# A change to a kernel

A Trainium2 kernel in raw Bass. Each change is traced through the code before it is run; then its result is given, and at the end why.

## The inputs

From the reference program:

~~~python
kernel_name = 'mk_seq_preln_d1_jaxref_r2_e58ca8'
~~~

The reference program's inputs, by name, type and shape:

~~~text
L0_attn_x: float32 [16, 1024, 512]
L0_attn_A_log: float32 [512, 16]
L0_attn_D: float32 [512]
L0_attn_x_proj_w: float32 [96, 512]
L0_attn_dt_proj_w: float32 [512, 64]
L0_attn_dt_proj_b: float32 [512]
L0_ffn_attention_mask: float32 [4, 1, 2048, 2048]
L0_ffn_position_ids: int32 [4, 2048]
L0_ffn_router_w: float32 [512, 1]
L0_ffn_router_b: float32 [1]
L0_ffn_wq: float32 [512, 512]
L0_ffn_wk: float32 [512, 512]
L0_ffn_wv: float32 [512, 512]
L0_ffn_wo: float32 [512, 512]
L0_ffn_w1: float32 [512, 2048]
L0_ffn_w2: float32 [2048, 512]
L0_ffn_ln1: float32 [512]
L0_ffn_ln2: float32 [512]
~~~

## The kernel

This version passes the check below. Parts that the changes do not touch are left out, as marked.

~~~python
from contextlib import ExitStack
import numpy as np
import concourse.bass as bass
from concourse import mybir
ALU = mybir.AluOpType
ACT = mybir.ActivationFunctionType
F32 = mybir.dt.float32
BF16 = mybir.dt.bfloat16
I32 = mybir.dt.int32
U32 = mybir.dt.uint32
AX = mybir.AxisListType
P = 128
EPS = 1e-5
B, L, D, N, R = 16, 1024, 512, 16, 64
CH = 32
NT = P // CH
CHUNKS = D // CH
GROUPS = N // NT
TILES = CHUNKS * GROUPS
TC = L // P
KD = D // P
HALF = 512
# ... lines 23 to 54 left out
LN2 = 7
# ... lines 56 to 59 left out
def psum_places():
    freed, user, place, before = [0, 1, 2], {2: (0, 0, "dx")}, {(0, 0, "dx"): 2}, {}
    for b in range(4):
        par = b % 2
        for c in range(CHUNKS):
            for use in (0, 1, 2, 3, "dx"):
# ... lines 66 to 71 left out
                assert place.setdefault(key, spot) == spot
                if spot in user:
                    was = user[spot]
                    before[key] = (was[0] - at[0], *was[1:])
                user[spot] = at
    return place, before
PLACE, BEFORE = psum_places()
# ... lines 79 to 85 stand in the diff
        def ps(name, shape, dt=F32):
            return ctx.enter_context(nc.psum_tensor(name, shape, dt))
        def sem(name):
            return semaphores.enter_context(nc.semaphore(name))
        place = ps("place", [P, 3, L])
        ps_y = ps("ps_y", [P, HALF])
        aux = ps("aux", [P, HALF])
        ident = sb("ident", [P, P])
        nsum = sb("nsum", [P, CH])
        xproj = sb("xproj", [P, KD, R + 2 * N])
        dtw = sb("dtw", [R, D])
        dtb = sb("dtb", [P, KD])
        dcol = sb("dcol", [P, KD])
        dskip = sb("dskip", [P, KD, P])
        a_neg = sb("a_neg", [P, CHUNKS * GROUPS])
        rw = sb("rw", [P, D])
        rb = sb("rb", [P, 1])
        xr = sb("xr", [P, 2, TC, D])
        xh = sb("xh", [P, 2, D])
        xhT = sb("xhT", [P, 3, 2, L])
        xpT = sb("xpT", [P, L])
        te = sb("te", [P, L])
        tu = sb("tu", [P, L])
        delT = sb("delT", [P, KD, L])
        dxT = sb("dxT", [P, KD, L])
        bmat = sb("bmat", [P, GROUPS, L])
# ... lines 112 to 118 stand in the diff
        r2 = sb("r2", [P, 9, TC])
        m1 = sb("m1", [P, 3, TC])
        m2 = sb("m2", [P, 3, TC])
        inp = sb("inp", [P, GROUPS, L])
        hid = sb("hid", [P, GROUPS, L])
        ch = sb("ch", [P, GROUPS, L])
        ysb = sb("ysb", [P, 2 * P])
        delr = sb("delr", [P, 2, L])
        dxr = sb("dxr", [P, 2, L])
        consts_in = sem("consts_in")
# ... lines 129 to 135 stand in the diff
        del_rep = [sem("del_rep_even"), sem("del_rep_odd")]
        dx_rep = [sem("dx_rep_even"), sem("dx_rep_odd")]
        repeating = sem("repeating")
        refining = sem("refining")
# ... lines 140 to 144 left out
        hid_ready = sem("hid_ready")
# ... lines 146 to 149 left out
        y_added = sem("y_added")
# ... lines 151 to 156 left out
        ln1 = sem("ln1")
        ln1_act = sem("ln1_act")
        ln2 = sem("ln2")
        ln2_act = sem("ln2_act")
        xh_ready = sem("xh_ready")
        eps_ready = sem("eps_ready")
        dx_made = [sem(f"dx_made_{k}") for k in range(KD)]
        pool_input = sem("pool_input")
        dskip_ready = sem("dskip_ready")
# ... lines 166 to 173 stand in the diff
        def inputs(b, c, g):
            return b * (TILES - len(OWN_AT)) + c * GROUPS + g - sum(p < c for p in OWN_AT)
        def pool_inputs(b, c):
# ... lines 177 to 179 left out
        def batches(body):
            for b in range(nb_run):
                body(b, b % 2)
        def is_last(b):
            return isinstance(b, int) and b == nb_run - 1
        block = ctx.enter_context(nc.Block())
        @block.sync
        def _(sp):
            HT = TC // 2
            def load_x(b, par, h):
                if has(b, 2):
                    sp.wait_ge(out_done[h], b * 16 - 16)
# ... lines 192 to 194 left out
            def store_x1(b, par):
                sp.wait_ge(y_added, b * CHUNKS + CHUNKS)
                sp.dma_start(x1_dram[b].rearrange("(t p) d -> p t d", p=P), xr[:, par]).then_inc(x1_out, 16)
            def store_out(b, par, h):
                sp.wait_ge(out_made, b * TC + (h + 1) * HT)
                sp.dma_start(out[b].rearrange("(t p) d -> p t d", p=P)[:, h * HT:(h + 1) * HT],
                             xr[:, par, h * HT:(h + 1) * HT]).then_inc(out_done[h], 16)
            def repeat(b, c):
                k, r = c // NT, CH * (c % NT)
                if r == 0:
                    sp.wait_ge(dx_made[k], b + 1)
                    sp.sem_inc(repeating, 1)
                if has(b, 1) or c >= 2:
                    sp.wait_ge(dx_ready, b * CHUNKS + c - 1)
                    if c >= 2 and c - 2 in OWN_AT:
                        sp.sem_inc(repeating, 1)
                        sp.wait_ge(pool_input, pool_inputs(b, c - 2))
                    elif c < 2 and c - 2 + CHUNKS in OWN_AT:
                        sp.sem_inc(repeating, 1)
                        sp.wait_ge(pool_input, pool_inputs(b - 1, c - 2 + CHUNKS))
                for n in range(NT):
                    sp.dma_start(dxr[n * CH:(n + 1) * CH, c % 2], dxT[r:r + CH, k]).then_inc(dx_rep[c % 2], 16)
                if has(b, 1) or c >= 2:
                    sp.wait_ge(decay_ready, tile(b, c - 1, 0))
                for n in range(NT):
                    sp.dma_start(delr[n * CH:(n + 1) * CH, c % 2], delT[r:r + CH, k]).then_inc(del_rep[c % 2], 16)
            def store_bc(b):
                sp.wait_ge(aux_emptied, b * NUSE + TC + 2)
                sp.sem_inc(repeating, 1)
                if has(b, 1):
                    for s in b_in + c_in:
                        sp.wait_ge(s, b * 16 * NT)
                sp.dma_start(bc_dram, xpT[R:R + 2 * N]).then_inc(bc_out, 16)
            def spread(b, g, which):
                if g == 0 and which == 0:
                    sp.wait_ge(bc_out, b * 16 + 16)
                    sp.sem_inc(repeating, 1)
                if has(b, 1):
                    if which == 0 and g == OWN and CHUNKS - 1 in OWN_AT:
                        sp.wait_ge(pool_input, pool_inputs(b - 1, CHUNKS - 1))
                    elif which == 0:
                        sp.wait_ge(inp_ready, inputs(b - 1, CHUNKS - 1, g) + 1)
                    else:
                        sp.wait_ge(ch_ready, tile(b - 1, CHUNKS - 1, g) + 1)
# ... lines 239 to 245 left out
            for dst, src in ((ident[:], ident_c), (nsum[:], nsum_c), (xproj[:], w_xproj), (dtw[:], w_dt),
                             (dtb[:], dt_b), (dcol[:], D_col), (a_neg[:], A_log), (rw[:], router_w),
                             (rb[:], router_b)):
                sp.dma_start(dst, src).then_inc(consts_in, 16)
# ... lines 250 to 256 left out
            def body(b, par):
                final = is_last(b)
                for c in range(CHUNKS):
# ... lines 260 to 264 left out
                    elif not final:
# ... lines 266 to 277 left out
                    if c == CHUNKS - 2:
                        for g in range(GROUPS):
                            spread(b + 1, g, 0)
                    if c == CHUNKS - 1:
                        for g in range(2, GROUPS):
# ... lines 283 to 294 stand in the diff
        def _(pe):
            def aux_free(b, key):
                u = USE[key]
                if has(b, 1) or u > 0:
                    pe.wait_ge(aux_emptied, b * NUSE + u)
            def turn_xhat(b, t):
                aux_free(b, ("xhat", t))
                pe.wait_ge(xh_ready, b * TC + t + 1)
                for k in range(KD):
                    last = pe.transpose(aux[:, k * P:(k + 1) * P], xh[:, t % 2, k * P:(k + 1) * P], ident[:])
                last.then_inc(aux_full, 1)
            def project(b, par, h, ks=range(KD)):
                if 0 in ks:
                    aux_free(b, ("proj", h))
                for k in ks:
                    last = pe.matmul(aux[0:R + 2 * N, :], xproj[:, k, :],
                                     xhT[:, xhat_slot(k, par)[0], xhat_slot(k, par)[1], h * HALF:(h + 1) * HALF],
# ... lines 312 to 330 left out
            def sum_states(b, par, c, g):
                if g == 0 and (has(b, 1) or c > 0):
                    pe.wait_ge(y_added, b * CHUNKS + c)
# ... lines 334 to 390 left out
                                if PROJECT[h][k] == (c, g):
                                    project(b + 1, 1 - par, h, (k,))
            batches(body)
# ... lines 394 to 400 stand in the diff
                act.wait_ge(aux_full, b * NUSE + USE[key] + 1)
            def normalise(b, par, t):
                if t == 0:
                    act.wait_ge(ln1, b * LN1 + LN1)
                if t >= 2:
                    act.wait_ge(aux_full, b * NUSE + t - 1)
                elif has(b, 1):
                    act.wait_ge(aux_full, b * NUSE - NUSE + TC - 1 + t)
                nc.scalar.activation(xh[:, t % 2, :], xr[:, par, t, :], ACT.Identity, scale=r1[:, 4, t:t + 1],
# ... lines 410 to 427 left out
            def z_half(b, k, h):
# ... lines 429 to 438 left out
                nc.scalar.activation(te[:, half], aux[:], ACT.Abs, bias=dtb[:, k:k + 1]).then_inc(z_act, 1)
                nc.scalar.activation(dxT[:, k, half], aux[:], ACT.Relu, bias=dtb[:, k:k + 1])\
                    .then_inc(aux_emptied, 1)
            def exp_log(b, k, parts=(0, 1, 2)):
                n = b * KD * ZACT + k * ZACT
                if 0 in parts:
                    act.wait_ge(z_act, n + 2)
                    nc.scalar.activation(te[:], te[:], ACT.Exp, scale=-1.0).then_inc(z_act, 1)
                if 1 in parts:
# ... lines 448 to 450 left out
                    nc.scalar.activation(tu[:], te[:], ACT.Identity, bias=1.0).then_inc(z_act, 1)
                    nc.scalar.activation(delT[:, k, :], te[:], ACT.Ln, bias=1.0).then_inc(z_act, 1)
# ... lines 453 to 455 left out
            def copy_step(b, k, h):
                aux_filled(b, ("s", k, h))
                nc.scalar.activation(delT[:, k, h * HALF:(h + 1) * HALF], aux[:], ACT.Copy).then_inc(aux_emptied, 1)
# ... lines 459 to 472 stand in the diff
                        nc.scalar.activation(m[:, 1, :], m[:, 0, :], ACT.Copy, scale=-1.0 / D).then_inc(chain_act, 1)
                    else:
                        t = i - 9
                        nc.scalar.activation(squares[:, norm, i % 2], xr[:, par, t, :], ACT.Square,
                                             bias=m[:, 1, t:t + 1], accum_out=m[:, 2, t:t + 1])\
                            .then_inc(chain_act, 1)
            def ln1_sums(b, par, steps):
                if 0 in steps:
                    for h in range(2):
                        act.wait_ge(x_in[par][h], (b - par) * 8 + 16)
                    if has(b, 1):
                        act.wait_ge(ln1, b * LN1)
                sums(b, par, steps, 0, m1, ln1_act)
                if 16 in steps:
                    rstd(b, ln1_act, r1, m1)
            def ln2_sums(b, par, steps):
                if 0 in steps:
                    act.wait_ge(y_added, b * CHUNKS + CHUNKS)
# ... lines 491 to 497 stand in the diff
                n = b * LN_ACT + 17
                act.wait_ge(chain_act, n)
                nc.scalar.activation(r[:, 0, :], m[:, 2, :], ACT.Identity, scale=1.0 / D, bias=eps[:])\
                    .then_inc(chain_act, 1)
                act.wait_ge(chain_act, n + 1)
                nc.scalar.activation(r[:, 1, :], r[:, 0, :], ACT.Ln).then_inc(chain_act, 1)
                act.wait_ge(chain_act, n + 2)
                nc.scalar.activation(r[:, 2, :], r[:, 1, :], ACT.Exp, scale=-0.5).then_inc(chain_act, 1)
            def make_out(b, par, t):
                if t % 4 == 0:
                    act.wait_ge(ln2, b * LN2 + LN2 - 1)
                    act.wait_ge(router_sum, b * TC + t + 4)
                    act.wait_ge(x1_out, b * 16 + 16)
                nc.scalar.activation(xr[:, par, t, :], xr[:, par, t, :], ACT.Identity, scale=r2[:, 7, t:t + 1],
                                     bias=r2[:, 6, t:t + 1]).then_inc(out_made, 1)
            def place_free(b, par, c, use):
# ... lines 514 to 516 left out
                if was == "dx":
                    act.wait_ge(inp_ready, inputs(b + back, was_c, 0) + GROUPS - (was_c in OWN_AT))
                else:
                    act.wait_ge(hid_ready, tile(b + back, was_c, was) + 1)
# ... lines 521 to 527 left out
            def copy_dx(b, par, c):
                act.wait_ge(dx_rep[c % 2], (b * (CHUNKS // 2) + c // 2 + 1) * 16 * NT)
                place_free(b, par, c, "dx")
                nc.scalar.activation(place[:, PLACE[par, c, "dx"], :], dxr[:, c % 2, :], ACT.Copy).then_inc(dx_ready, 1)
            def copy_y(b, c):
                act.wait_ge(ch_summed, tile(b, c, GROUPS - 1) + 1)
# ... lines 534 to 536 left out
            def copy_x1(b, par, c):
# ... lines 538 to 540 left out
                nc.scalar.activation(xr[:, par, :, c * CH:(c + 1) * CH].rearrange("p (q t) d -> p t q d", t=2),
                                     ps_y[:, 2 * P:4 * P].rearrange("p (t q d) -> p t q d", t=2, q=4),
                                     ACT.Copy).then_inc(y_added, 1)
# ... lines 544 to 638 left out
        def _(dve):
            def make_input(b, par, c, g):
# ... lines 641 to 644 left out
                if has(b, 1) or c > 0:
                    dve.wait_ge(hid_ready, tile(b, c, g) - GROUPS + 1)
                nc.vector.tensor_tensor(inp[:, g, :], place[:, PLACE[par, c, "dx"], :], bmat[:, g, :], ALU.mult).then_inc(inp_ready, 1)
            def scan(b, par, c, g):
# ... lines 649 to 653 left out
                if has(b, 1) or c > 0:
                    dve.wait_ge(ch_ready, tile(b, c, g) - GROUPS + 1)
                nc.vector.tensor_tensor_scan(hid[:, g, :], place[:, PLACE[par, c, g], :], inp[:, g, :],
                                             0.0, ALU.mult, ALU.add).then_inc(hid_ready, 1)
            def router(b, par, h):
                if h == 0:
# ... lines 660 to 662 left out
                    dve.wait_ge(ln2_act, b * LN_ACT + 9)
# ... lines 664 to 671 left out
            for k in range(KD):
                nc.vector.tensor_scalar(dskip[:, k, :], ident[:], dcol[:, k:k + 1], None, ALU.mult)\
                    .then_inc(dskip_ready, 1)
            for g in range(GROUPS):
                make_input(0, 0, 0, g)
            def body(b, par):
                final = is_last(b)
                other = 1 - par
                for c in range(CHUNKS):
                    for g in range(GROUPS):
# ... lines 682 to 684 left out
                    for g in range(GROUPS):
                        if g == OWN and (c + 1) % CHUNKS in OWN_AT:
                            continue
                        if c < CHUNKS - 1:
                            make_input(b, par, c + 1, g)
# ... lines 690 to 700 stand in the diff
                pool.wait_ge(chain_act, b * LN_ACT + LN_ACT)
                n = b * per
                nc.gpsimd.tensor_tensor(r[:, 3, :], r[:, 2, :], r[:, 2, :], ALU.mult).then_inc(chain, 1)
# ... lines 704 to 706 left out
                pool.sem_inc(refining, 1)
                nc.gpsimd.tensor_scalar(r[:, 3, :], r[:, 5, :], -0.5, 1.5, ALU.mult, ALU.add).then_inc(chain, 1)
# ... lines 709 to 712 left out
            def ln1_finish(b):
                if has(b, 1):
                    pool.wait_ge(xh_ready, b * TC)
                newton(b, m1, r1, ln1, ln1_act, LN1)
            def ln2_finish(b):
# ... lines 718 to 720 left out
                pool.sem_inc(refining, 1)
                nc.gpsimd.tensor_scalar(r2[:, 7, :], r2[:, 4, :], 1.0, None, ALU.add).then_inc(ln2, 1)
            def route(b):
                pool.wait_ge(router_sum, b * TC + TC)
                nc.gpsimd.tensor_tensor(r2[:, 3, :], r2[:, 8, :], r2[:, 4, :], ALU.mult).then_inc(ln2, 1)
                pool.wait_ge(ln2, b * LN2 + LN2)
                pool.sem_inc(refining, 1)
                nc.gpsimd.tensor_tensor(wcol[:, bass.ds(b * TC, TC)], r2[:, 3, :], rb[:].to_broadcast([P, TC]),
                                        ALU.add).then_inc(wcol_ready, 1)
            def make_input(b, c):
                pool.wait_ge(dx_rep[c % 2], (b * (CHUNKS // 2) + c // 2 + 1) * 16 * NT)
                pool.wait_ge(hid_ready, tile(b, c, 0))
                nc.gpsimd.tensor_tensor(inp[:, OWN, :], dxr[:, c % 2, :], bmat[:, OWN, :], ALU.mult)\
                    .then_inc(pool_input, 1)
            def delta(b, par, k, step):
                n = b * 2 * 3 + k * 3
                if step == 0:
                    pool.wait_ge(z_act, b * KD * ZACT + k * ZACT + ZACT)
                    nc.gpsimd.tensor_tensor(tu[:], tu[:], te[:], ALU.add).then_inc(delta_step, 1)
                elif step == 1:
                    pool.wait_ge(delta_step, n + 1)
                    nc.gpsimd.tensor_tensor(delT[:, k, :], delT[:, k, :], tu[:], ALU.add).then_inc(delta_step, 1)
# ... lines 743 to 755 left out
            def body(b, par):
                final = is_last(b)
                for c in range(CHUNKS):
                    for g in range(GROUPS):
                        pool.wait_ge(hid_ready, tile(b, c, g) + 1)
                        if c == 0:
                            pool.wait_ge(c_in[g], (b + 1) * 16 * NT)
                        if has(b, 1) or c > 0:
                            pool.wait_ge(ch_summed, tile(b, c, g) - GROUPS + 1)
                        nc.gpsimd.tensor_tensor(ch[:, g, :], hid[:, g, :], cmat[:, g, :],
                                                ALU.mult).then_inc(ch_ready, 1)
                        if (c, g) in DELTA:
# ... lines 768 to 770 left out
                            elif not final:
# ... lines 772 to 781 left out
            for k, steps in ((0, 4), (1, 3)):
                for step in range(steps):
                    delta(0, 0, k, step)
# ... lines 785 to 791 stand in the diff
BM, SM = 4, 2048
LOWEST = -3.0e38
MAGIC = 12582912.0
# ... lines 795 to 798 left out
BANK_USES = {
    "t0": ["up0", "up2", "gT0", "gT2", "hnT", "v"],
    "t1": ["h2T", "up1", "up3", "gT1", "gT3"],
    "m0": ["q", "qT", "mask", "o"],
    "m1": ["k", "kT", "down", "attn"],
# ... lines 804 to 806 left out
def use_number(i, use):
    bank = BANK_OF[use]
    uses = BANK_USES[bank]
    ahead = len(AHEAD) if bank == "t0" else 0
    if isinstance(i, int) and i == -1:
        return AHEAD.index(use)
    if isinstance(i, int) and i == 0:
        return ahead + [u for u in uses if u not in MLP].index(use)
    skipped = sum(u in MLP for u in uses)
# ... lines 816 to 822 stand in the diff
            return ctx.enter_context(nc.sbuf_tensor(name, shape, dt))
        def sem(name):
            return semaphores.enter_context(nc.semaphore(name))
        banks = {name: ctx.enter_context(nc.psum_tensor(f"ps_{name}", [P, n, HALF], F32))
                 for name, n in (("s", 4), ("t0", 1), ("t1", 1), ("m0", 1), ("m1", 1))}
        one = {name: banks[name][:, 0, :] for name in ("t0", "t1", "m0", "m1")}
        ident = sb("identf", [P, P])
        token = sb("token", [P, TC])
        batch = sb("batch", [B, 3])
        inv = sb("inv", [P, HD // 2])
        w_qkv = sb("w_qkv", [P, 3, KD, D])
# ... lines 834 to 838 left out
        top = sb("top", [B, K])
        topi = sb("topi", [B, K], U32)
        rows_f = sb("rows_f", [B, 5, K])
# ... lines 842 to 844 left out
        idx_bc = sb("idx_bc", [P, B, K])
# ... lines 846 to 864 left out
        msel = sb("msel", [P, K])
        prob = sb("prob", [P, H, K])
# ... lines 867 to 874 left out
        wts = act_up[0:B].rearrange("p (e t) -> p e t", e=2)
# ... lines 876 to 878 left out
        sq2 = sb("sq2", [P, D], BF16)
        st = sb("st", [P, 6])
        v1 = sb("v1", [P, 2, 24])
# ... lines 882 to 888 stand in the diff
        cols_done = sem("cols_done")
        idxbc_full = sem("idxbc_full")
        pos_first = sem("pos_first")
        pos_in = sem("pos_in")
        angle = sem("angle")
        full = {b: sem(f"full_{b}") for b in banks}
        free = {b: sem(f"free_{b}") for b in banks}
# ... lines 896 to 899 left out
        norm = sem("norm")
# ... lines 901 to 915 left out
        def steps(eng, body):
# ... lines 917 to 934 left out
        def filled(eng, i, use):
            eng.wait_ge(full[BANK_OF[use]], use_number(i, use) + 1)
            return BANK_OF[use]
# ... lines 938 to 944 stand in the diff
                             (inv[:], inv_c)):
                sp.dma_start(dst, src).then_inc(setup_in, 16)
            for dst, src in ((w_qkv[:, 0], wq), (w_qkv[:, 1], wk), (w_qkv[:, 2], wv), (g1[:], ln1), (w_o[:], wo),
                             (g2[:], ln2), (w_1[:], w1), (w_2[:], w2)):
                sp.dma_start(dst, src).then_inc(loaded, 16)
        @block.gpsimd
        def _(pool):
            def take_index(a, dst, j):
                nc.gpsimd.tensor_copy(dst, cols_i[:, j, bass.ds(a, 1)]).then_inc(idx_copied, 1)
            def gather_x(a, par):
# ... lines 955 to 959 left out
                pool.sem_inc(gathering, 1)
                pool.indirect_dma_start(
                    out=xg[:, par, :], out_offset=None, in_=x1_dram,
                    in_offset=bass.IndirectOffsetOnAxis(ap=idx_x[:, par], axis=0)).then_inc(x_in[par], 16)
            def gather_mask(a, par):
# ... lines 965 to 968 left out
                pool.wait_ge(idx_copied, copied_before(a, "mask") + 1)
                pool.sem_inc(gathering, 1)
# ... lines 971 to 973 left out
            def scatter(m, pm):
# ... lines 975 to 977 left out
                pool.sem_inc(scattering, 1)
# ... lines 979 to 982 left out
            def copied_before(a, which):
# ... lines 984 to 988 left out
                at = ("x", "mask").index(which)
# ... lines 990 to 994 left out
            def body(i, par):
                if not (isinstance(i, int) and i >= B - 1):
                    gather_x(i + 1, 1 - par)
# ... lines 998 to 1004 stand in the diff
                    in_offset=bass.IndirectOffsetOnAxis(ap=cols_i[:, 1, b:b + 1], axis=0),
                ).then_inc(arrived, 16)
            gather_x(0, 0)
# ... lines 1008 to 1011 left out
            steps(pool, body)
        @block.tensor
        def _(pe):
            pe.wait_ge(setup_in, 16 * SETUP_DMAS)
            pe.wait_ge(topk, TOPK)
            for j in range(4):
                last = pe.transpose(one["t0"][:, j * B:(j + 1) * B], rows_f[:, j, :], ident[0:B, 0:B])
            last = pe.transpose(one["t0"][:, 4 * B:5 * B], top[:], ident[0:B, 0:B])
            last.then_inc(cols_full, 1)
            for b in range(B):
                last = pe.matmul(banks["s"][:, b // 4, (b % 4) * K:(b % 4 + 1) * K], sel16[:, b, :],
# ... lines 1023 to 1032 left out
            def turn_hn(i):
                pe.wait_ge(norm, (i + 1) * NORM + NORM)
                fill(pe, i, "hnT")
                turn("t0", hn)
            def values(i, ks=range(KD)):
                if 0 in ks:
                    pe.wait_ge(free["t0"], use_number(i, "hnT") + 1)
# ... lines 1040 to 1042 left out
                if KD - 1 in ks:
                    last.then_inc(full["t0"], 1)
            def down(i, j):
# ... lines 1046 to 1048 left out
                if j == 3:
                    last.then_inc(full["m1"], 1)
            pe.wait_ge(folded, FOLDED)
            pe.wait_ge(cols_done, 5)
            turn_hn(-1)
            pe.wait_ge(free["t0"], use_number(-1, "hnT") + 1)
            def body(i, par):
# ... lines 1056 to 1060 left out
                if not mlp(i):
                    values(-1)
                    pe.wait_ge(cols_done, 6)
# ... lines 1064 to 1074 left out
                if mlp(i):
                    pe.wait_ge(free["t1"], use_number(i, "h2T") + 1)
# ... lines 1077 to 1079 left out
                if attention(i):
# ... lines 1081 to 1090 left out
                    last.then_inc(full["m0"], 1)
                    pe.wait_ge(free["m0"], use_number(i, "qT") + 1)
                    pe.wait_ge(free["m1"], use_number(i, "kT") + 1)
# ... lines 1094 to 1120 left out
                if attention(i):
                    pe.wait_ge(free["s"], use_number(i, "aT") + 1)
                    pe.wait_ge(free["t0"], use_number(i - 1, "v") + 1)
# ... lines 1124 to 1131 left out
                    last.then_inc(full["m0"], 1)
                    if not final(i):
                        values(i)
                    pe.wait_ge(free["m0"], use_number(i, "o") + 1)
# ... lines 1136 to 1139 left out
        def _(act):
# ... lines 1141 to 1151 left out
            def inverse_root(chain, n, chain_act, na, var, spare, root):
                act.wait_ge(chain, n)
                nc.scalar.activation(spare, var, ACT.Ln).then_inc(chain_act, 1)
                act.wait_ge(chain_act, na + 1)
                nc.scalar.activation(root, spare, ACT.Exp, scale=-0.5).then_inc(chain_act, 1)
            def prepare(a, par):
                v = v1[:, par, :]
                inverse_root(norm, a * NORM + 8, norm_act, a * 5, v[:, 0:1], v[:, 7:8], v[:, 2:3])
                act.wait_ge(norm, a * NORM + 13)
# ... lines 1161 to 1166 left out
            def copy_ahead(i, par):
                if not (isinstance(i, int) and i == -1):
                    act.wait_ge(full["m1"], use_number(i, "k") + 1)
                copy(i, "hnT", hnT[:])
            def copy_v(i, par):
                if not (isinstance(i, int) and i <= 0):
                    act.wait_ge(full["m0"], use_number(i - 1, "o") + 1)
                copy(i, "v", vsb[:, par, :])
            def sine_and_cosine(first, last, steps):
                act.wait_ge(angle, steps)
# ... lines 1177 to 1218 left out
            steps(act, body)
        @block.vector
        def _(dve):
            V = nc.vector
            chain = [0]
            def link(ins):
# ... lines 1225 to 1237 stand in the diff
                link(V.tensor_scalar(rows_f[:, j, :], rows_f[:, 4, :], scale, batch[:, j:j + 1], ALU.mult, ALU.add))
            link(V.tensor_scalar(rows_f[:, 3, :], top[:], top[:, K - 1:K], None, ALU.is_le))
            assert chain[0] == TOPK
            dve.wait_ge(cols_full, 1)
            t0 = one["t0"]
            for j in range(3):
                V.tensor_copy(cols_i[:, j, :], t0[:, j * B:(j + 1) * B]).then_inc(cols_done, 1)
            V.tensor_copy(notsel[:], t0[:, 3 * B:4 * B]).then_inc(cols_done, 1)
            V.tensor_copy(wsel[:], t0[:, 4 * B:5 * B]).then_inc(cols_done, 1)
            def newton(sem_, at, r0, v, t, u, r):
# ... lines 1248 to 1251 left out
                V.tensor_scalar(t, u, -0.5, 1.5, ALU.mult, ALU.add).then_inc(sem_, 1)
# ... lines 1253 to 1257 left out
            def statistics(a, par):
# ... lines 1259 to 1261 left out
                if not (isinstance(a, int) and a == 0):
                    dve.wait_ge(full["t0"], use_number(a - 2, "hnT") + 1)
                if not (isinstance(a, int) and a <= 1):
                    dve.wait_ge(norm2, (a - 2) * NORM2 + 1)
                V.bn_stats(st[:], xg[:, par, :]).then_inc(norm, 1)
                dve.wait_ge(norm, at + 1)
                V.tensor_tensor(c(3), st[:, 1:2], st[:, 4:5], ALU.add).then_inc(norm, 1)
                V.tensor_tensor(c(4), st[:, 1:2], st[:, 4:5], ALU.subtract).then_inc(norm, 1)
                V.tensor_tensor(c(5), st[:, 2:3], st[:, 5:6], ALU.add).then_inc(norm, 1)
                dve.wait_ge(norm, at + 4)
                V.tensor_scalar(c(1), c(3), 0.5, None, ALU.mult).then_inc(norm, 1)
                V.tensor_tensor(c(6), c(4), c(4), ALU.mult).then_inc(norm, 1)
                V.tensor_scalar(c(5), c(5), 1.0 / D, EPS, ALU.mult, ALU.add).then_inc(norm, 1)
                dve.wait_ge(norm, at + 7)
                V.scalar_tensor_tensor(c(0), c(6), 0.25, c(5), ALU.mult, ALU.add).then_inc(norm, 1)
            def centre(a, par):
# ... lines 1278 to 1281 left out
                V.tensor_scalar(xn[:, par, :], xg[:, par, :], c(1), c(6), ALU.subtract, ALU.mult).then_inc(norm, 1)
            def mean_square(a, par):
                dve.wait_ge(norm_act, a * 5 + 3)
                V.tensor_scalar(column(par, 9), column(par, 8), 1.0 / D, 1e-6, ALU.mult, ALU.add).then_inc(norm, 1)
            def scale_rows(a, par):
# ... lines 1287 to 1289 left out
                dve.wait_ge(norm, at + 14)
                newton(norm, at + 14, c(11), c(9), c(12), c(13), c(14))
                V.tensor_scalar(hn[:], xn[:, par, :], c(14), None, ALU.mult).then_inc(norm, 1)
            def make_base(a, par):
                if not (isinstance(a, int) and a <= 1):
                    dve.wait_ge(row_ready, a - 1)
                V.scalar_tensor_tensor(base[:, par, :], xn[:, par, :], notsel[:, bass.ds(a, 1)], xg[:, par, :],
                                       ALU.mult, ALU.add).then_inc(based, 1)
            dve.wait_ge(cols_done, 5)
# ... lines 1299 to 1325 left out
            V.tensor_copy(idx_bc[:].rearrange("p b k -> p (b k)"),
                          banks["s"][:].rearrange("p j k -> p (j k)")).then_inc(cols_done, 1)
            dve.wait_ge(cols_done, 6)
            dve.wait_ge(angle, ANGLE + 2)
            def one_hot(a):
                if not (isinstance(a, int) and a == 0):
                    dve.wait_ge(full["m0"], use_number(a - 1, "mask") + 1)
# ... lines 1333 to 1335 left out
            def rotate(i, j):
# ... lines 1337 to 1344 left out
                if not (isinstance(i, int) and i == 0):
                    dve.wait_ge(full[("m0", "m1")[j]], use_number(i - 1, ("qT", "kT")[j]) + 1)
# ... lines 1347 to 1354 left out
                V.tensor_tensor(y[:, :, 1, :], y[:, :, 1, :], r[:, :, 1, :], ALU.add).then_inc(rope, 1)
            def body(i, par):
# ... lines 1357 to 1359 left out
                if attention(i):
                    for j, use in enumerate(("q", "k")):
                        rotate(i, j)
                        dve.wait_ge(rope, i * ROPE + 6 * j + 4)
                        dve.sem_inc(free[BANK_OF[use]], 1)
                    one_hot(a)
                    bank = filled(dve, i, "GT")
                    V.tensor_scalar(GT[:], banks["s"][:, 0:2, :].rearrange("p j (k t) -> p (j k) t", t=P),
                                    LOWEST, None, ALU.max).then_inc(free[bank], 1)
# ... lines 1369 to 1376 left out
                    V.tensor_copy(msel[:], one[bank][:, 0:K]).then_inc(free[bank], 1)
                    filled(dve, i, "scores")
                    dve.wait_ge(free[bank], use_number(i, "mask") + 1)
# ... lines 1380 to 1388 left out
                    V.tensor_reduce(mx[:, 0, :], p3, AX.X, ALU.max).then_inc(soft, 1)
# ... lines 1390 to 1396 left out
                    V.tensor_reduce(mx[:, 1, :], p3, AX.X, ALU.add).then_inc(soft, 1)
# ... lines 1398 to 1410 left out
                if mlp(i):
                    bank = filled(dve, i, "down")
                    V.tensor_tensor(x1f[:, pm, :], one[bank], x1f[:, pm, :], ALU.add).then_inc(free[bank], 1)
# ... lines 1414 to 1417 left out
                    V.scalar_tensor_tensor(row[:, pm, :], x1f[:, pm, :], wsel[:, bass.ds(m, 1)], base[:, pm, :],
                                           ALU.mult, ALU.add).then_inc(row_ready, 1)
                if attention(i):
# ... lines 1421 to 1425 left out
                    V.tensor_tensor(x1f[:, par, :], one[bank], xn[:, par, :], ALU.add).then_inc(norm2, 1)
                    dve.wait_ge(norm2, n2 + 1)
                    dve.sem_inc(free[bank], 1)
                    dve.wait_ge(norm2_act, a * 3 + 1)
                    V.tensor_scalar(v[:, 17:18], v[:, 16:17], 1.0 / D, 1e-6, ALU.mult, ALU.add).then_inc(norm2, 1)
                    dve.wait_ge(norm2_act, a * 3 + 3)
                    newton(norm2, n2 + 2, v[:, 19:20], v[:, 17:18], v[:, 20:21], v[:, 21:22], v[:, 22:23])
                    V.tensor_scalar(h2[:, par, :], x1f[:, par, :], v[:, 22:23], None, ALU.mult).then_inc(norm2, 1)
            steps(dve, body)
NORM = 19
# ... lines 1436 to 1450 stand in the diff
    m = np.arange(P)
    batch_rows = np.zeros((B, B, P), np.float32)
    batch_rows[np.arange(B), np.arange(B)] = 1
    b = np.arange(B)
    bm = np.minimum(b, BM - 1)
    inv = 1.0 / np.float32(10000.0) ** (np.arange(0, HD, 2, dtype=np.float32) / np.float32(HD))
    return {
        "ident": np.eye(P, dtype=np.float32),
        "state_sum": (m[:, None] % CH == np.arange(CH)[None]).astype(np.float32),
        "batch_rows": batch_rows,
        "token": (m[:, None] + P * np.arange(TC)[None]).astype(np.float32),
        "batch_first": np.stack([b * L, bm * SM, bm * SM * (SM // L)], 1).astype(np.float32),
        "inv_freq": np.broadcast_to(inv.astype(np.float32), (P, HD // 2)),
    }
def kernel(**inputs):
# ... lines 1466 to 1472 left out
    arrays = {
# ... lines 1474 to 1479 left out
        "router_w": np.broadcast_to(i["L0_ffn_router_w"].reshape(1, D), (P, D)),
        "router_b": np.broadcast_to(i["L0_ffn_router_b"].reshape(1, 1), (P, 1)),
        "mask": i["L0_ffn_attention_mask"].reshape(-1, L),
        "pos": i["L0_ffn_position_ids"].reshape(-1, 1),
        "ln1": i["L0_ffn_ln1"].reshape(KD, P).T,
        "ln2": i["L0_ffn_ln2"].reshape(KD, P).T,
    }
    for name in ("wq", "wk", "wv", "wo", "w1", "w2"):
        arrays[name] = rows(i[f"L0_ffn_{name}"])
    arrays.update(shape_constants(np))
    arrays = {k: np.ascontiguousarray(v) for k, v in arrays.items()}
    nc = bacc.Bacc("TRN2", target_bir_lowering=False, num_devices=1, dynamic_dma_scratch_size=8192)
    a = {k: nc.dram_tensor(f"in_{k}", v.shape, mybir.dt.from_np(v.dtype), kind="ExternalInput").ap()
# ... lines 1493 to 1500 stand in the diff
~~~

## The check

Each version is built for the chip and then run in the instruction-level simulator with its race detector on. The run must end, and the outputs must be finite and agree with the reference within bounds. A version can fail by a data race, a semaphore race, a deadlock, NaN or inf, wrong values, a read of memory that it has not written, or a refusal by the build. The simulator fills memory that was never written with NaN and refuses most reads of bytes that still belong to an earlier tile.

## Change 1, to the kernel above

~~~diff
--- before.py
+++ after.py
@@ -79,7 +79,7 @@
 def xhat_slot(k, par):
     return (0, k) if k < 2 else (1 + par, k - 2)
 def scan_phase(nc, semaphores, x, A_log, w_xproj, w_dt, dt_b, D_col, router_w, router_b, ident_c, nsum_c, bc_dram,
-               x1_dram, w_dram, out, nb_run=B):
+               x1_dram, out, nb_run=B):
     with ExitStack() as ctx:
         def sb(name, shape, dt=F32):
             return ctx.enter_context(nc.sbuf_tensor(name, shape, dt))
@@ -112,7 +112,6 @@
         cmat = sb("cmat", [P, GROUPS, L])
         junk = sb("junk", [P, D], BF16)
         wcol = sb("wcol", [P, B * TC])
-        wrow = te[:, 0:P]
         eps = sb("eps", [P, 1])
         squares = sb("squares", [P, 2, 2, D], BF16)
         r1 = sb("r1", [P, 9, TC])
@@ -129,7 +128,6 @@
         x_in = [[sem(f"x_in_{p}{h}") for h in "ab"] for p in ("even", "odd")]
         x1_out = sem("x1_out")
         out_done = [sem("out_done_a"), sem("out_done_b")]
-        w_out = sem("w_out")
         bc_out = sem("bc_out")
         b_in = [sem(f"b_in_{g}") for g in range(GROUPS)]
         c_in = [sem(f"c_in_{g}") for g in range(GROUPS)]
@@ -166,8 +164,8 @@
         router_sum = sem("router_sum")
         wcol_ready = sem("wcol_ready")
         out_made = sem("out_made")
+        last_summed = sem("last_summed")
         wt_ready = sem("wt_ready")
-        wrow_ready = sem("wrow_ready")
         NCONST = 9
         def tile(b, c, g):
             return b * TILES + c * GROUPS + g
@@ -283,12 +281,8 @@
                             spread(b + 1, g, 1)
             batches(body)
             store_x1(nb_run - 1, 1)
-            sp.wait_ge(wrow_ready, 1)
-            sp.dma_start(w_dram.rearrange("b (t p) -> (b t) p", p=P)[0:nb_run * TC], wrow[0:nb_run * TC])\
-                .then_inc(w_out, 16)
             for h in range(2):
                 store_out(nb_run - 1, 1, h)
-            sp.wait_ge(w_out, 16)
             sp.wait_ge(bc_out, 16 * nb_run)
             sp.wait_ge(x1_out, 16 * nb_run)
         @block.tensor
@@ -394,7 +388,11 @@
             turn_y(nb_run - 1, 1, CHUNKS - 1)
             pe.wait_ge(wcol_ready, nb_run)
             pe.wait_ge(aux_emptied, nb_run * NUSE)
-            pe.transpose(aux[0:nb_run * TC, 0:P], wcol[:, 0:nb_run * TC], ident[:]).then_inc(wt_ready, 1)
+            pe.wait_ge(hid_ready, tile(nb_run - 1, CHUNKS - 1, GROUPS - 1) + 1)
+            for t in range(TC):
+                last = pe.transpose(place[0:nb_run, 0, t * P:(t + 1) * P],
+                                    wcol[:].rearrange("p (b t) -> p t b", t=TC)[:, t], ident[:])
+            last.then_inc(wt_ready, 1)
         @block.scalar
         def _(act):
             def aux_filled(b, key):
@@ -459,14 +457,18 @@
             def copy_rw(b, emptied):
                 act.wait_ge(aux_emptied, emptied)
                 nc.scalar.activation(aux[:], rw[:], ACT.Copy).then_inc(rw_ready, 1)
-            def sums(b, par, steps, norm, m, chain_act):
+            def sums(b, par, steps, norm, m, chain_act, shared=()):
                 n = b * LN_ACT
                 for i in steps:
                     if i in (8, 9):
                         act.wait_ge(chain_act, n + i)
                     elif has(b, 1) or i >= 2:
                         act.wait_ge(chain_act, n + max(i - 1, 0))
-                    if i < 8:
+                    if i == 8 and norm == 1 and is_last(b):
+                        act.wait_ge(last_summed, 1)
+                    if i in shared:
+                        act.sem_inc(chain_act, 1)
+                    elif i < 8:
                         nc.scalar.activation(squares[:, norm, i % 2], xr[:, par, i, :], ACT.Identity,
                                              accum_out=m[:, 0, i:i + 1]).then_inc(chain_act, 1)
                     elif i == 8:
@@ -491,7 +493,7 @@
                     if has(b, 1):
                         act.wait_ge(ln2, b * LN2)
                         act.wait_ge(router_sum, b * TC)
-                sums(b, par, steps, 1, m2, ln2_act)
+                sums(b, par, steps, 1, m2, ln2_act, range(4, 8) if is_last(b) else ())
                 if 16 in steps:
                     rstd(b, ln2_act, r2, m2)
             def rstd(b, chain_act, r, m):
@@ -690,11 +692,12 @@
                         elif not final:
                             make_input(b + 1, other, 0, g)
             batches(body)
+            dve.wait_ge(y_added, nb_run * CHUNKS)
+            dve.wait_ge(ln2, (nb_run - 1) * LN2)
+            nc.vector.tensor_reduce(m2[:, 0, 4:8], xr[:, 1, 4:8, :], AX.X, ALU.add).then_inc(last_summed, 1)
             last = nb_run - 1
             for h in range(2):
                 router(last, 1, h)
-            dve.wait_ge(wt_ready, 1)
-            nc.vector.tensor_copy(wrow[0:nb_run * TC], aux[0:nb_run * TC, 0:P]).then_inc(wrow_ready, 1)
         @block.gpsimd
         def _(pool):
             def newton(b, m, r, chain, chain_act, per):
@@ -785,7 +788,7 @@
             batches(body)
             ln2_finish(nb_run - 1)
             route(nb_run - 1)
-    return out_done
+    return out_done, wt_ready
 K = 128
 KS = K - 1
 H, HD, F = 16, 32, 2048
@@ -816,7 +819,7 @@
     if isinstance(i, int) and i == B:
         return i * len(uses) - skipped + [u for u in uses if u in MLP].index(use)
     return ahead + i * len(uses) - skipped + uses.index(use)
-def ffn_phase(nc, semaphores, w_dram, x1_dram, out, mask, pos, wq, wk, wv, wo, w1, w2, ln1, ln2, ident_c, sel16_c, token_c,
+def ffn_phase(nc, semaphores, wt_ready, x1_dram, out, mask, pos, wq, wk, wv, wo, w1, w2, ln1, ln2, ident_c, sel16_c, token_c,
               batch_c, inv_c, out_done):
     with ExitStack() as ctx:
         def sb(name, shape, dt=F32):
@@ -882,7 +885,6 @@
         mx = sb("mx", [P, 3, H])
         setup_in = sem("setup_in")
         loaded = sem("loaded")
-        wts_in = sem("wts_in")
         folded = sem("folded")
         topk = sem("topk")
         cols_full = sem("cols_full")
@@ -938,7 +940,6 @@
         block = ctx.enter_context(nc.Block())
         @block.sync
         def _(sp):
-            sp.dma_start(wts[:, 0, :], w_dram).then_inc(wts_in, 16)
             for h in range(2):
                 sp.wait_ge(out_done[h], 16 * B)
             for dst, src in ((ident[:], ident_c), (sel16[:], sel16_c), (token[:], token_c), (batch[:], batch_c),
@@ -998,7 +999,7 @@
                     gather_mask(i + 1, 1 - par)
                 if mlp(i):
                     scatter(i - 1, 1 - par)
-            pool.wait_ge(cols_done, 5)
+            pool.wait_ge(cols_done, 3)
             def gather_pos(b, arrived):
                 pool.indirect_dma_start(
                     out=pos_i[:, b:b + 1], out_offset=None, in_=pos,
@@ -1225,13 +1226,16 @@
                 chain[0] += 1
                 ins.then_inc(topk, 1)
                 dve.wait_ge(topk, chain[0])
-            dve.wait_ge(wts_in, 16)
+            dve.wait_ge(wt_ready, 1)
             for r in range(K // 8):
                 now, then = wts[:, r % 2, :], wts[:, 1 - r % 2, :]
+                if r == 0:
+                    now = banks["s"][0:B, 0:2, :].rearrange("p j t -> p (j t)")
                 eight = slice(8 * r, 8 * r + 8)
                 link(V.max(top[:, eight], now))
                 link(V.max_index(topi[:, eight], top[:, eight], now))
-                link(V.match_replace(then, top[:, eight], now, LOWEST))
+                if r < K // 8 - 1:
+                    link(V.match_replace(then, top[:, eight], now, LOWEST))
             link(V.tensor_copy(rows_f[:, 4, :], topi[:]))
             dve.wait_ge(setup_in, 16 * SETUP_DMAS)
             for j, scale in enumerate((1.0, 1.0, 2.0)):
@@ -1436,15 +1440,15 @@
 NORM2 = 7
 ROPE = 12
 SOFT = 5
-TOPK = 3 * (K // 8) + 5
+TOPK = 3 * (K // 8) + 4
 ANGLE = 9
 FOLDED = 3 * KD + KD
-def layernorm_scan_and_chosen_tokens(nc, a, out, x1_dram, w_dram, bc_dram):
+def layernorm_scan_and_chosen_tokens(nc, a, out, x1_dram, bc_dram):
     with ExitStack() as semaphores:
-        out_done = scan_phase(
+        out_done, wt_ready = scan_phase(
                    nc, semaphores, a["x"], a["A_log"], a["w_xproj"], a["w_dt"], a["dt_b"], a["D_col"],
-                   a["router_w"], a["router_b"], a["ident"], a["state_sum"], bc_dram, x1_dram, w_dram, out)
-        ffn_phase(nc, semaphores, w_dram, x1_dram.rearrange("b l d -> (b l) d"), out.rearrange("b l d -> (b l) d"),
+                   a["router_w"], a["router_b"], a["ident"], a["state_sum"], bc_dram, x1_dram, out)
+        ffn_phase(nc, semaphores, wt_ready, x1_dram.rearrange("b l d -> (b l) d"), out.rearrange("b l d -> (b l) d"),
                   a["mask"], a["pos"], a["wq"], a["wk"], a["wv"], a["wo"], a["w1"], a["w2"], a["ln1"], a["ln2"],
                   a["ident"], a["batch_rows"], a["token"], a["batch_first"], a["inv_freq"], out_done)
 def shape_constants(np):
@@ -1493,8 +1497,7 @@
          for k, v in arrays.items()}
     out = nc.dram_tensor("out_rows", (B, L, D), mybir.dt.float32, kind="ExternalOutput").ap()
     x1 = nc.dram_tensor("x1_rows", (B, L, D), mybir.dt.float32, kind="Internal").ap()
-    w = nc.dram_tensor("router_weights", (B, L), mybir.dt.float32, kind="Internal").ap()
     bc = nc.dram_tensor("b_and_c", (2 * N, L), mybir.dt.float32, kind="Internal").ap()
-    layernorm_scan_and_chosen_tokens(nc, a, out, x1, w, bc)
+    layernorm_scan_and_chosen_tokens(nc, a, out, x1, bc)
     r = run_bass_kernel_spmd(nc, [{f"in_{k}": v for k, v in arrays.items()}], core_ids=[0])
     return r.results[0]["out_rows"]
~~~

### Trace

1. Hunks in order.
   - `scan_phase` loses `w_dram`; `wrow = te[:, 0:P]`, `w_out` and `wrow_ready` go; `last_summed` is added.
   - SP loses the `wrow` store and its two waits.
   - PE's final transpose of `wcol` into `aux` becomes TC transposes into `place[0:nb_run, 0, ...]`, after a new `hid_ready` wait.
   - `sums` gains `shared`: steps 4 to 7 of the last batch's second norm become `act.sem_inc`, and step 8 waits for `last_summed`.
   - DVE gains a `tensor_reduce` into `m2[:, 0, 4:8]` and loses the `wrow` copy.
   - `scan_phase` returns `wt_ready`; `ffn_phase` loses `w_dram`, `wts_in` and the load of `wts[:, 0, :]`.
   - Pool waits for `cols_done` 3 instead of 5.
   - DVE top-k reads `banks["s"][0:B, 0:2, :]` at r = 0, skips the last `match_replace`, and TOPK falls by one.
   - The callers drop `w`.

2. Transpose shapes. `wcol` is [P, 128], written by `wcol[:, bass.ds(b * TC, TC)]`, so column b*8+t holds batch b, row block t. The view `"p (b t) -> p t b"` at t is [128, 16] with step 8. Its transpose is [16, 128], at columns t*128 of `place[0:16, 0, :]`. Row b, column t*128+p is then token t*128+p of batch b, the (B, L) order the DRAM round trip gave. Each output is 512 bytes: t = 0..3 fill the first bank, t = 4..7 the second, and none crosses a bank. Clearing of written-bits by later transposes leaves data in place, as the Trainium skill's PSUM page states, and nothing accumulates here. Partitions 0..15 and fp32 output are legal.

3. Is `place` slot 0 free? Scans read `place[:, PLACE[par, c, g], :]` and increment `hid_ready`; inputs read the "dx" places earlier on DVE. PE waits for `tile(15, 15, 3) + 1` = 1024 (CHUNKS 16, GROUPS 4, TILES 64), the last scan. ACT's copies into `place` precede the DVE reads that wait for them. The final batch has no next input from `elif not final`. The `wcol_ready` wait to 16 covers the source. Closed on the printed lines.

4. Does the second phase read the same bytes? `place` [P, 3, 1024] fp32 is the first PSUM tensor, 12 KiB: banks 0 to 5; `ps_y` is 6 and `aux` 7. In `ffn_phase`, `"s"` with 4 banks comes first in the dictionary, hence banks 0 to 3 if allocation restarts from the bottom after the ExitStack closes. `banks["s"][0:B, 0:2]` is then bank 0 and bank 1, partitions 0..15: 1024 contiguous values, exactly what PE wrote. Nobody writes them under the name `ps_s`. They are physically written, so no NaN; a raw tensor is an address and no pool tile release is printed between. A name-based refusal remains a residual risk.

5. Is that read ordered? PE's `last.then_inc(wt_ready, 1)` is on the eighth transpose; matmuls complete in program order, as the Trainium skill's TensorE page says. DVE waits `wt_ready` 1, and the semaphore stack is the outer one. The next write of `s` in PE's printed code is the `sel16` matmul after `pe.wait_ge(topk, TOPK)`. Every DVE step is linked before that, so the write follows the read.

6. Top-k trips. r = 0: now = PSUM, then = `wts[:, 1]`. r = 1: now = `wts[:, 1]`, then = `wts[:, 0]`. r = 2: now = `wts[:, 0]`. So `wts[:, 0]` is written at r = 1 before its first read. r = 15: max and index only; nothing later reads the replaced copy. Count: 15*3 + 2 = 47, copy 48, three row ops 51, `is_le` 52. TOPK = 48 + 4 = 52, so the assertion holds. DVE has at most one PSUM tensor input in each; `top[:, eight]` is SBUF. Legal.

7. Pool at 3. `for j in range(3)` writes `cols_i` with the first three increments, on a strict FIFO engine. `gather_pos` reads `cols_i[:, 1]`, `take_index` reads `cols_i[:, j]`. `notsel` and `wsel`, increments 4 and 5, are not read by any printed pool line before the loop. The DVE chain waits `setup_in`, whose loads follow `out_done`, so gathers still follow that. Closed.

8. `tensor_reduce`. Last batch is 15, par 1, so `xr[:, 1, 4:8, :]` is right: [P, 4, 512] to [P, 4]. `y_added` 256 orders it after `copy_x1`. The overwritten `m2[:, 0, 4:8]` was last read at step 8 of batch 14; DVE waits `ln2` 15*LN2, which follows that batch's ACT chain. The consumer, step 8, waits `last_summed` 1. `make_out` overwrites `xr` only after `ln2` of batch 15, which needs step 8. Closed.

9. Cycle? DVE waits for `y_added` (ACT, via PE's `turn_y`) and for `ln2` of batch 14 (pool). ACT's step 8 needs DVE after its batches; `y_added` comes before `ln2_sums`. Pool's `ln2_finish(15)` needs ACT and `router` follows the reduce. Where pool and DVE route batch 14 is left out, but ACT's own `ln2_sums` already waited for the same `ln2` value. No cycle shown.

10. `sem_inc` on ACT. Step 4 waits n+3 and increments while the activation of step 3 may still be running, because a sequencer increment is no completion signal, as the Trainium skill's PSUM page warns. So step 5's wait for n+4 can be met by step 4's increment alone, without step 3's completion. Does anything rest on it? Steps 5, 6 and 7 touch no memory. Step 8 waits n+8, which needs all eight increments, step 3's included. The data order holds. Both increments come from ACT's own stream; a detector strict about same-engine increments could object, which is the suspicion left open.

11. Removed waits. SP no longer waits `w_out`; DVE's first top-k writes no longer follow an SP load. DVE has `wt_ready`, covering PE, pool's `route` and the scans. ACT's last `make_out` is not covered by it; the end of `nc.Block()` must order the engines, and that is not printed. SP's old `wts` load also preceded the `out_done` waits, so in-flight stores beside `wts` are not new; the addresses of `top` and `topi` are in the left-out part of the layout.

12. Weighing. Values, counts, banks and dependencies close. The riskiest new access is `now = banks["s"][0:B, 0:2, :]`, closed by `dve.wait_ge(wt_ready, 1)` and by `place` and `s` both being first in PSUM. Open risks, in order: a semaphore race at the `shared` increments, a name-based refusal of that PSUM read, and a phase-boundary race. None is certain, so a pass is forecast.

Verdict before the run: it passes the check (chance of passing: 66 in 100).

### Result

The version read memory that it had not written, or went out of bounds.

~~~text
RuntimeError: Attempt to read data for psum tensor ps_s (id: 4) accessed memory that's potentially conflicting with
  - place (line 87, 
~~~

## Why change 1 failed

Another version passed the same check. Against the failing version:

~~~diff
--- before.py
+++ after.py
@@ -79,7 +79,7 @@
 def xhat_slot(k, par):
     return (0, k) if k < 2 else (1 + par, k - 2)
 def scan_phase(nc, semaphores, x, A_log, w_xproj, w_dt, dt_b, D_col, router_w, router_b, ident_c, nsum_c, bc_dram,
-               x1_dram, out, nb_run=B):
+               x1_dram, out, place, nb_run=B):
     with ExitStack() as ctx:
         def sb(name, shape, dt=F32):
             return ctx.enter_context(nc.sbuf_tensor(name, shape, dt))
@@ -87,7 +87,6 @@
             return ctx.enter_context(nc.psum_tensor(name, shape, dt))
         def sem(name):
             return semaphores.enter_context(nc.semaphore(name))
-        place = ps("place", [P, 3, L])
         ps_y = ps("ps_y", [P, HALF])
         aux = ps("aux", [P, HALF])
         ident = sb("ident", [P, P])
@@ -819,15 +818,17 @@
     if isinstance(i, int) and i == B:
         return i * len(uses) - skipped + [u for u in uses if u in MLP].index(use)
     return ahead + i * len(uses) - skipped + uses.index(use)
-def ffn_phase(nc, semaphores, wt_ready, x1_dram, out, mask, pos, wq, wk, wv, wo, w1, w2, ln1, ln2, ident_c, sel16_c, token_c,
+def ffn_phase(nc, semaphores, place, wt_ready, x1_dram, out, mask, pos, wq, wk, wv, wo, w1, w2, ln1, ln2, ident_c, sel16_c, token_c,
               batch_c, inv_c, out_done):
     with ExitStack() as ctx:
         def sb(name, shape, dt=F32):
             return ctx.enter_context(nc.sbuf_tensor(name, shape, dt))
         def sem(name):
             return semaphores.enter_context(nc.semaphore(name))
-        banks = {name: ctx.enter_context(nc.psum_tensor(f"ps_{name}", [P, n, HALF], F32))
-                 for name, n in (("s", 4), ("t0", 1), ("t1", 1), ("m0", 1), ("m1", 1))}
+        places = place[:].rearrange("p a (j t) -> p (a j) t", t=HALF)
+        banks = {"s": places[:, 0:4], "t0": places[:, 4:5], "t1": places[:, 5:6]}
+        for name in ("m0", "m1"):
+            banks[name] = ctx.enter_context(nc.psum_tensor(f"ps_{name}", [P, 1, HALF], F32))
         one = {name: banks[name][:, 0, :] for name in ("t0", "t1", "m0", "m1")}
         ident = sb("identf", [P, P])
         token = sb("token", [P, TC])
@@ -1445,10 +1446,11 @@
 FOLDED = 3 * KD + KD
 def layernorm_scan_and_chosen_tokens(nc, a, out, x1_dram, bc_dram):
     with ExitStack() as semaphores:
+        place = semaphores.enter_context(nc.psum_tensor("place", [P, 3, L], F32))
         out_done, wt_ready = scan_phase(
                    nc, semaphores, a["x"], a["A_log"], a["w_xproj"], a["w_dt"], a["dt_b"], a["D_col"],
-                   a["router_w"], a["router_b"], a["ident"], a["state_sum"], bc_dram, x1_dram, out)
-        ffn_phase(nc, semaphores, wt_ready, x1_dram.rearrange("b l d -> (b l) d"), out.rearrange("b l d -> (b l) d"),
+                   a["router_w"], a["router_b"], a["ident"], a["state_sum"], bc_dram, x1_dram, out, place)
+        ffn_phase(nc, semaphores, place, wt_ready, x1_dram.rearrange("b l d -> (b l) d"), out.rearrange("b l d -> (b l) d"),
                   a["mask"], a["pos"], a["wq"], a["wk"], a["wv"], a["wo"], a["w1"], a["w2"], a["ln1"], a["ln2"],
                   a["ident"], a["batch_rows"], a["token"], a["batch_first"], a["inv_freq"], out_done)
 def shape_constants(np):
~~~

The message names the reader, `ps_s`, and the conflicting tensor, `place`. PE ends the scan phase by writing `place[0:nb_run, 0, t * P:(t + 1) * P]`. `place` was entered on the `ctx` of `scan_phase`, so its lifetime ends with that function.

`ffn_phase` then allocates the PSUM tensor `ps_s`. Before any write to it, DVE reads `banks["s"][0:B, 0:2, :]` at `r == 0`. The only printed writer of data for that read used `place`, so the checker finds bytes of an earlier tensor under a new one. The deciding rule is the check's own: the simulator "refuses most reads of bytes that still belong to an earlier tile". The wait on `wt_ready` gives order, not ownership.

The repair enters `place` once on `semaphores`, which spans both phases, and passes it to both. `"s"` becomes `places[:, 0:4]`, so the first two banks of `"s"` are `place[:, 0]` itself. That cures it: writer and reader share one tensor, and the address no longer depends on two allocations coinciding.

Harm on a chip is unclear (not run). If both tensors started at the same bank, the ordered read would return the right weights. The message shows a conflict, not equal starts, and no printed line fixes the addresses.

The trace in hindsight. Step 4 met the cause and let it go. It wrote "Nobody writes them under the name `ps_s`", then set that aside with "a raw tensor is an address and no pool tile release is printed between". No pool tile release is indeed printed, but the conclusion drawn from that is wrong: `ctx.enter_context(nc.psum_tensor(name, shape, dt))` inside `with ExitStack() as ctx` releases `place` when `scan_phase` returns, and the check states that the simulator refuses most reads of bytes that still belong to an earlier tile. Those lines settled the forecast before the run.

The same step supposed that `place` and `"s"` both start at bank 0, with an "if" for the second; no printed line says so. Step 12 then counted the read as closed by `wt_ready` and by that shared start, and listed the refusal only as an open risk, below the `shared` increments.

Step 10's suspicion about `act.sem_inc(chain_act, 1)` was not the fault: the repair diff does not touch those lines, and that version passed. The count of 52 for `TOPK` in step 6 and of 1024 in step 3 recount correctly.

To carry over. When a change hands data between phases through on-chip memory instead of DRAM, check that the writer and the first reader use one tensor whose scope spans both. A semaphore and a matching address do not satisfy this simulator.
